# A change to a kernel

A Trainium2 kernel in raw Bass. Each change is traced through the code before it is run; then its result is given, and at the end why.

## The inputs

From the reference program:

~~~python
kernel_name = 'mk_prb_d2_jaxref_r8_0fd839'
~~~

The reference program's inputs, by name, type and shape:

~~~text
L0_attn_x: float32 [8, 512, 128]
L0_attn_W_qkv: float32 [128, 384]
L0_attn_W_proj: float32 [128, 128]
L0_attn_b_proj: float32 [128]
L0_attn_lambda_q1: float32 [4]
L0_attn_lambda_k1: float32 [4]
L0_attn_lambda_q2: float32 [4]
L0_attn_lambda_k2: float32 [4]
L0_attn_subln_w: float32 [8]
L0_ffn_weight: float32 [128, 128]
L0_ffn_bias: float32 [128]
L1_attn_w_qkv: float32 [128, 384]
L1_attn_w_proj: float32 [128, 128]
L1_ffn_k0: bool [256, 512]
L1_ffn_k1: bool [512, 512]
L1_ffn_k2: bool [512, 128]
L1_ffn_s0: float32 []
L1_ffn_s1: float32 []
L1_ffn_s2: float32 []
~~~

## The kernel

This version passes the check below. Parts that the changes do not touch are left out, as marked.

~~~python
from contextlib import ExitStack
import numpy as np
import concourse.bass as bass
from concourse import mybir
ALU = mybir.AluOpType
ACT = mybir.ActivationFunctionType
AX = mybir.AxisListType
F32 = mybir.dt.float32
F32R = mybir.dt.float32r
BF16 = mybir.dt.bfloat16
I32 = mybir.dt.int32
U8 = mybir.dt.uint8
P = 128
NSEQ, N, D = 8, 512, 128
T = N // P
H, HD = 16, 8
STEPS = 16
PARTS = 2
RING = 4
DQK = (4, 8)
MAPS = (2, 1)
ROWS = tuple(PARTS * PARTS * d for d in DQK)
THIRDS = 3
THIRD_ROWS = 8 * DQK[0]
Q_PLACES = ((0, slice(0, 3)), (1, slice(3, 6)), (2, slice(6, 7)))
K_PLACES = ((0, slice(0, 7, 3)), (1, slice(1, 5, 3)), (2, slice(2, 6, 3)))
LAST_PLACE, LAST_PART = 7, (2, 1)
TILES = 4
TILE_ROWS = 32
HEADS = (2 * H, H)
SCALE = (4 ** -0.5, 8 ** -0.5)
BOUND = (60.0, 84.0)
NORM_LIMIT = tuple(b * b * (1 - 2.0 ** -6) for b in BOUND)
VW = HD + 1
VHEAD = 2 * VW
VROW = (H - 1) * VHEAD + 32 + 2
FF = 512
NF = FF // P
BLOCK = 32
FP6_MAX = 7.5
SCALE_EPS = 1e-30
EPS = 1e-5
FLT_MAX = float(np.finfo(np.float32).max)
SQUARE_CLAMP = 2e19
LAMBDA_INIT = 0.8 - 0.6 * float(np.exp(-0.3 * 12))
RSQRT_SEED = float(0x5F3759DF)
NEWTON = 3
RSQRT_OPS = 2 + 3 * NEWTON
RSQRT_HALF = 2 + 3
WARM = 60
WARM_AGAIN = 16
ORDER = ([("A", 0), ("B", 0), ("A", 1), ("B", 1), ("C", 0)] + [(kind, b - (kind == "C")) for b in range(2, 6) for kind in "ABC"]
         + [("A", 6), ("B", 6), ("A", 7), ("B", 7), ("C", 5), ("C", 6), ("C", 7)])
UNITS = len(ORDER)
INDEX = {unit: u for u, unit in enumerate(ORDER)}
TAKER = dict(x_t0="dve", x_t1="dve", q0="dve", k0="dve", v0="dve", q1="dve", k1="dve", v1="dve",
             qk_norm1="dve", w_t="dve", quant_mm="dve",
             project0="dve", project1="dve", ff0="act", ff1="act", ff1_b="act", ff2="act", ff2_b="act", ff_t="dve",
             fast="dve")
PE_ONLY = ("ff1", "ff2")
PROLOGUE = [*(("norm0", 0, part) for part in range(5)), ("fast_cols", 0), ("x_t0", 0), ("bound0", 0),
            ("fast", 0, "q", 0), ("fast", 0, "q", 1), ("fast", 0, "k", 0), ("q0", 0), ("k0", 0), ("exact0", 0)]
FAST = (("q", 0), ("q", 1), ("k", 0), ("k", 1))
IN_BRANCH = (*(("fast", 0, *f) for f in FAST[:3]), ("q0", 0), ("k0", 0))
OWN_BANK = {("fast", 0, "q", 0): 4, ("fast", 0, "q", 1): 2, ("fast", 0, "k", 0): 5, ("q0", 0): None}
FIRST = [
    {0: [("v0", 0)], 1: [("fast", 0, "k", 1)], 3: [("setup", 0)], 5: [("quant", 0, 0), ("quant", 0, 1)],
     6: [("quant", 0, 2), ("quant", 0, 3), ("quant", 0, 4), ("quant", 0, 5)], 9: [("take", 0, "A", 0)],
     10: [("quant", 0, 6), ("quant_w", 0), ("norm0", 1, 0)], 12: [("norm0", 1, 1)], 13: [("w_t", 0), ("norm0", 1, 2)],
     14: [("quant_mm", 0), ("norm0", 1, 3)],
     15: [("norm0", 1, 4), ("x_t0", 1), ("regroup", 0, "A", 0), ("take", 0, "A", 1), ("regroup", 0, "A", 1)]},
    {0: [("lambda", 0)], 1: [("bias", 0), ("q0", 1)], 3: [("quant", 1, 0)], 4: [("quant", 1, 1), ("quant", 1, 2)], 5: [("k0", 1)],
     6: [("quant", 1, 3)], 7: [("quant", 1, 4), ("v0", 1)], 9: [("exact0", 1), ("take", 0, "B", 0)],
     10: [("regroup", 0, "B", 0), ("quant", 1, 5)], 11: [("quant", 1, 6)], 12: [("bias", 1)],
     13: [("quant_mm", 1), ("norm0", 2, 0), ("norm0", 2, 1)], 14: [("norm0", 2, 2), ("norm0", 2, 3)], 15: [("take", 0, "B", 1)]},
    {1: [("norm0", 2, 4), ("regroup", 0, "B", 1)], 2: [("x_t0", 2), ("combine", 0, 0), ("combine", 0, 1)],
     3: [("q0", 2), ("combine", 0, 2), ("combine", 0, 3), ("combine", 0, 4)], 4: [("k0", 2)], 5: [("combine", 0, 5)],
     6: [("out_t0", 0)], 7: [("exact0", 2)], 8: [("project0", 0), ("norm1", 0, 0)],
     9: [("take", 1, "A", 0), ("norm1", 0, 1), ("norm1", 0, 2), ("norm1", 0, 3)], 11: [("norm1", 0, 4), ("regroup", 1, "A", 0)],
     12: [("x_t1", 0)], 13: [("q1", 0)], 14: [("rope", 0, "q", 0), ("ff0", 0, 0)], 15: [("rope", 0, "q", 1), ("k1", 0)]},
    {0: [("take", 1, "A", 1), ("rope", 0, "k", 0)], 2: [("rope", 0, "k", 1), ("ff0", 0, 1)], 3: [("qk_norm1", 0)], 4: [("v1", 0)],
     5: [("exact1", 0), ("ff0", 0, 2)], 6: [("ff0", 0, 3)], 8: [("ff1", 0, 0)], 9: [("regroup", 1, "A", 1), ("take", 1, "B", 0)],
     10: [("regroup", 1, "B", 0)], 11: [("ff1_b", 0, 0)], 13: [("quant", 2, 0), ("quant", 2, 1), ("quant", 2, 2)],
     14: [("quant", 2, 3), ("quant", 2, 4), ("ff1", 0, 1)], 15: [("quant", 2, 5), ("quant", 2, 6)]},
    {0: [("ff1_b", 0, 1)], 1: [("ff1", 0, 2), ("take", 1, "B", 1), ("ff1_b", 0, 2)], 2: [("regroup", 1, "B", 1)],
     3: [("bias", 2), ("combine", 1, 0), ("combine", 1, 1), ("combine", 1, 2)], 4: [("quant_mm", 2)], 5: [("combine", 1, 3)],
     6: [("ff1", 0, 3), ("combine", 1, 4), ("ff1_b", 0, 3), ("combine", 1, 5), ("out_t0", 1)], 9: [("take", 0, "C", 0), ("v0", 2)],
     10: [("regroup", 0, "C", 0), ("project0", 1), ("norm1", 1, 0)], 11: [("norm1", 1, 1), ("norm1", 1, 2), ("norm1", 1, 3)],
     12: [("norm1", 1, 4), ("ff2", 0), ("ff2_b", 0)], 14: [("x_t1", 1)], 15: [("ff_t", 0)]},
]
LOOP = [
    {0: [("ff0", -1, 0)], 1: [("take", -2, "C", 1), ("ff0", -1, 1)], 2: [("regroup", -2, "C", 1), ("q1", -1)],
     4: [("rope", -1, "q", 0), ("rope", -1, "q", 1), ("ff0", -1, 2)], 5: [("out_t1", -2), ("k1", -1)],
     7: [("rope", -1, "k", 0), ("rope", -1, "k", 1), ("v1", -1)], 9: [("take", 0, "A", 0), ("qk_norm1", -1)], 10: [("ff0", -1, 3)],
     11: [("regroup", 0, "A", 0), ("project1", -2)], 12: [("exact1", -1)], 13: [("ff1", -1, 0), ("ff1_b", -1, 0), ("norm0", 1, 0)],
     14: [("ff1", -1, 1), ("norm0", 1, 1)], 15: [("ff1_b", -1, 1), ("norm0", 1, 2)]},
    {0: [("ff1", -1, 2), ("norm0", 1, 3)], 1: [("take", 0, "A", 1), ("norm0", 1, 4), ("ff1_b", -1, 2)],
     2: [("regroup", 0, "A", 1), ("x_t0", 1)], 3: [("quant", 1, 0)], 4: [("q0", 1)],
     5: [("quant", 1, 1), ("quant", 1, 2), ("quant", 1, 3)], 6: [("ff1", -1, 3), ("quant", 1, 4)], 7: [("ff1_b", -1, 3)],
     9: [("take", 0, "B", 0), ("k0", 1), ("quant", 1, 5)], 10: [("quant", 1, 6)], 11: [("regroup", 0, "B", 0)],
     12: [("bias", 1), ("quant_mm", 1)], 14: [("exact0", 1), ("ff2", -1)]},
    {1: [("take", 0, "B", 1), ("ff2_b", -1)], 2: [("regroup", 0, "B", 1)], 3: [("combine", 0, 0)], 4: [("v0", 1), ("combine", 0, 1)],
     5: [("combine", 0, 2), ("combine", 0, 3)], 6: [("ff_t", -1)], 7: [("combine", 0, 4)], 8: [("combine", 0, 5), ("out_t0", 0)],
     9: [("take", -1, "C", 0), ("regroup", -1, "C", 0), ("project0", 0), ("norm1", 0, 0)], 11: [("norm1", 0, 1), ("norm1", 0, 2)],
     13: [("norm1", 0, 3), ("norm1", 0, 4)], 14: [("x_t1", 0)]},
]
LAST = [
    {0: [("ff0", 5, 0)], 1: [("take", 4, "C", 1), ("ff0", 5, 1)],
     2: [("regroup", 4, "C", 1), ("q1", 5), ("rope", 5, "q", 0), ("rope", 5, "q", 1)], 3: [("out_t1", 4)], 4: [("ff0", 5, 2)],
     5: [("k1", 5)], 7: [("rope", 5, "k", 0), ("project1", 4)], 8: [("rope", 5, "k", 1), ("take", 6, "A", 0)], 9: [("ff0", 5, 3)],
     10: [("v1", 5)], 11: [("qk_norm1", 5)], 12: [("regroup", 6, "A", 0)],
     13: [("exact1", 5), ("ff1", 5, 0), ("ff1_b", 5, 0), ("norm0", 7, 0)], 14: [("norm0", 7, 1), ("ff1", 5, 1), ("norm0", 7, 2)],
     15: [("ff1_b", 5, 1)]},
    {0: [("ff1", 5, 2), ("norm0", 7, 3)], 1: [("take", 6, "A", 1), ("norm0", 7, 4), ("ff1_b", 5, 2)],
     2: [("regroup", 6, "A", 1), ("x_t0", 7), ("quant", 7, 0)], 3: [("quant", 7, 1)],
     4: [("q0", 7), ("quant", 7, 2), ("quant", 7, 3), ("quant", 7, 4), ("quant", 7, 5)], 6: [("ff1", 5, 3)],
     7: [("ff1_b", 5, 3), ("k0", 7)], 8: [("bias", 7)], 10: [("quant", 7, 6)], 11: [("take", 6, "B", 0), ("regroup", 6, "B", 0)],
     12: [("exact0", 7), ("v0", 7)], 14: [("ff2", 5)]},
    {0: [("ff2_b", 5)], 1: [("take", 6, "B", 1)], 2: [("regroup", 6, "B", 1), ("v_move", 5), ("combine", 6, 0)],
     3: [("combine", 6, 1), ("combine", 6, 2), ("ff_t", 5)], 4: [("combine", 6, 3)],
     5: [("combine", 6, 4), ("quant_mm", 7), ("combine", 6, 5)], 6: [("out_t0", 6)], 7: [("project0", 6), ("norm1", 6, 0)],
     9: [("take", 7, "A", 0)], 10: [("norm1", 6, 1), ("norm1", 6, 2), ("norm1", 6, 3)], 11: [("norm1", 6, 4)],
     12: [("regroup", 7, "A", 0), ("x_t1", 6)], 13: [("q1", 6)], 14: [("rope", 6, "q", 0), ("rope", 6, "q", 1), ("ff0", 6, 0)],
     15: [("k1", 6)]},
    {0: [("take", 7, "A", 1), ("regroup", 7, "A", 1)], 1: [("v1", 6)], 2: [("rope", 6, "k", 0), ("rope", 6, "k", 1), ("ff0", 6, 1)],
     4: [("qk_norm1", 6)], 5: [("ff0", 6, 2)], 6: [("exact1", 6), ("ff0", 6, 3)], 8: [("ff1", 6, 0)],
     9: [("take", 7, "B", 0), ("ff1_b", 6, 0)], 10: [("regroup", 7, "B", 0), ("ff1", 6, 1)], 12: [("ff1_b", 6, 1)],
     13: [("ff1", 6, 2)], 14: [("ff1_b", 6, 2)], 15: [("ff1", 6, 3), ("ff1_b", 6, 3)]},
    {1: [("take", 7, "B", 1), ("regroup", 7, "B", 1), ("ff2", 6), ("ff2_b", 6)],
     2: [("v_move", 6), ("combine", 7, 0), ("combine", 7, 1)], 3: [("combine", 7, 2), ("combine", 7, 3)],
     4: [("combine", 7, 4), ("combine", 7, 5), ("ff_t", 6)], 5: [("out_t0", 7)], 6: [("project0", 7), ("norm1", 7, 0)],
     7: [("norm1", 7, 1)], 8: [("norm1", 7, 2)], 9: [("take", 5, "C", 0)],
     10: [("norm1", 7, 3), ("norm1", 7, 4), ("regroup", 5, "C", 0)], 11: [("x_t1", 7)], 12: [("q1", 7)],
     13: [("rope", 7, "q", 0), ("rope", 7, "q", 1), ("ff0", 7, 0)], 14: [("k1", 7), ("rope", 7, "k", 0)]},
    {1: [("take", 5, "C", 1), ("v1", 7)], 2: [("rope", 7, "k", 1), ("regroup", 5, "C", 1)], 3: [("qk_norm1", 7)], 4: [("out_t1", 5)],
     5: [("project1", 5)], 6: [("ff0", 7, 1)], 7: [("ff0", 7, 2)], 8: [("exact1", 7), ("take", 6, "C", 0)], 9: [("ff0", 7, 3)],
     10: [("regroup", 6, "C", 0)], 11: [("ff1", 7, 0), ("ff1_b", 7, 0)], 14: [("ff1", 7, 1), ("ff1_b", 7, 1)]},
    {1: [("take", 6, "C", 1)], 2: [("regroup", 6, "C", 1)], 3: [("out_t1", 6), ("project1", 6)], 6: [("ff1", 7, 2), ("ff1_b", 7, 2)],
     7: [("ff1", 7, 3), ("ff1_b", 7, 3)], 9: [("ff2", 7), ("take", 7, "C", 0)], 10: [("regroup", 7, "C", 0)], 12: [("ff2_b", 7)],
     15: [("ff_t", 7)]},
]
EPILOGUE = [("take", 7, "C", 1), ("regroup", 7, "C", 1), ("out_t1", 7), ("project1", 7)]
def of_body(table, b):
    return {s: [(name, b + off, *args) for name, off, *args in items] for s, items in table.items()}
TABLE = [*FIRST, *(of_body(table, b) for b in range(2, 6) for table in LOOP), *LAST]
LAST_JOB = EPILOGUE[-1]
def is_job(item):
    return item[0] in TAKER and item[0] not in PE_ONLY
class Plan:
    def __init__(self):
        self.made, self.taken, self.before = {}, {}, {}
        n, last = dict(dve=0, act=0), None
        for item in [*PROLOGUE, *(item for table in TABLE for s in range(STEPS) for item in table.get(s, [])), *EPILOGUE]:
            own_bank = item in OWN_BANK
            if item[0] in TAKER or item[0] in ("exact0", "exact1"):
                self.before[item] = None if own_bank else last
            if is_job(item):
# ... lines 158 to 162 left out
PLAN = Plan()
# ... lines 164 to 177 left out
    def pairs(self, s):
        return [(2 * (self.first_step + s) + half) % 3 for half in range(2)]
    def slot(self, s):
        return (self.first_step + s) % 3
def values_free(layer, b):
    U = Unit(INDEX["C" if layer else "A", b])
    earlier = [u for u in range(U.u) if Unit(u).v == U.v]
    return STEPS * (earlier[-1] + 1) if earlier else 0
def rows(ap, n):
    return ap.unsqueeze(len(ap.shape)).broadcast_to(list(ap.shape) + [n])
def two_layers(nc, x_in, w_qkv0, w_proj0, b_proj0, lq1, lk1, lq2, lk2, subln, w_ffn0, b_ffn0,
               w_qkv1, w_proj1, k0, k1, k2, s0, s1, s2, rope, out):
    with ExitStack() as ctx:
        def sb(name, shape, dt):
            return ctx.enter_context(nc.sbuf_tensor(name, shape, dt))
        def sem(name):
            return ctx.enter_context(nc.semaphore(name))
        ps_s = ctx.enter_context(nc.psum_tensor("ps_s", [P, 6, N], F32))
        ps_pv = ctx.enter_context(nc.psum_tensor("ps_pv", [P, N], F32))
        ps_misc = ctx.enter_context(nc.psum_tensor("ps_misc", [P, N], F32))
# ... lines 198 to 250 left out
        q_blk = sb("q_blk", [P, 3, N // BLOCK], F32)
        fast = sb("fast", [P, 38], F32)
        fast_low, fast_sign, fast_ones = fast[:, 32:34], fast[:, 34:36], fast[:, 36:38]
        fast_w, fast_hi = tmp[:, 2, :], h0_lo
        recip = sb("recip", [P, N // BLOCK, 2], F32)
# ... lines 256 to 264 left out
        parts_dram = nc.dram_tensor("parts_dram", [1 + NSEQ, 2, 4 * P, N], F32, kind="Internal").ap()
        thirds_dram = nc.dram_tensor("thirds_dram", [NSEQ - 1, 2, 8 * P, N], BF16, kind="Internal").ap()
# ... lines 267 to 272 left out
        fast_rounded = sem("fast_rounded")
# ... lines 274 to 311 left out
        job_made = sem("job_made")
# ... lines 313 to 318 left out
        qk_loaded = dict(A0=sem("qk_loaded_a0"), B0=sem("qk_loaded_b0"), A=sem("qk_loaded_a"), B=sem("qk_loaded_b"),
                         C=sem("qk_loaded_c"), D=sem("qk_loaded_d"))
# ... lines 321 to 332 left out
        LN_OPS = 7 + RSQRT_OPS
        SPLIT_OPS = 2
        ROPE_OPS = 3
        QUANT_OPS, QUANT_W_OPS = 15, 13
        QUANT_AT = (0, 4, 5, 7, 9, 11, 13, 15)
        COMBINE_OPS = 7 + RSQRT_OPS
        SHIFT_OPS, SHIFT_ADDED = (3, 1, 1), 3
        BOUND_OPS, BOUND0_OPS = 8, 5
        GEN_HEADS = (HEADS[0], HEADS[1], HEADS[0])
        GEN_MADE = tuple(n * T + 1 for n in GEN_HEADS)
        GEN_USES = (HEADS[0] * T + 1, HEADS[1] * T + 8, HEADS[0] * T + 14)
        W_DMAS, FF_DMAS = 20, 5
        SETUP_OPS = 23
        FAST_OPS = 6
        K_ONES = 16 * 2 * TILES
        FIRST_WRITTEN = 16 * PARTS
        LOADED = 16 * 2 * TILES
        SHIFTED = 16 * PARTS
        THIRD_OPS = 2
        THIRDS_WRITTEN = 16 * MAPS[0] * (THIRDS + 1)
        def loaded(U):
            return LOADED * (U.times + 1) - (16 * TILES if U.u == 0 else 0)
        def general(layer, b):
            return (1, b) if layer == 1 else (0, 0) if b == 0 else (2, b - 1)
        TAKEN = dict(dve=job_taken, act=job_taken_act)
        def wait(eng, s, value):
            if value > 0:
                eng.wait_ge(s, value)
        def wait_taken(eng, item):
            e, n = PLAN.taken[item]
            eng.wait_ge(TAKEN[e], n)
        def own_instruction(eng):
            eng.sem_inc(waits_passed, 1)
        def operands(U):
            q, k = (q_c, k_c) if U.layer == 1 or U.first else (q_ab, k_ab)
            return q, k, (4 if U.stack in ("A0", "B", "D") else 0), 4
        def flag_of(layer, b):
            p = 1 + b if layer == 1 else 0
            return flags[0:1, p:p + 1]
        def bank_of(item):
            if item in OWN_BANK:
                return ps_pv[:] if OWN_BANK[item] is None else ps_s[:, OWN_BANK[item], :]
            return ps_misc[:]
        def parts_of(layer, b, i):
            return parts_dram[1 + b if layer == 1 else 0, i].rearrange("(s a p) n -> s a p n", s=MAPS[layer], a=PARTS * PARTS)
        def thirds_of(b, i):
            return thirds_dram[b - 1, i].rearrange("(s a p) n -> s a p n", s=MAPS[0], a=8)
# ... lines 380 to 392 left out
        def write_last(eng, b):
            eng.wait_ge(shift_ops[1], SHIFT_OPS[1] * (b + 1))
            own_instruction(eng)
            for i in range(2):
                eng.dma_start(parts_of(1, b, i)[0, 3], qk_parts[:, i, 1].bitcast(F32)).then_inc(parts_written[i], 16)
        def write_thirds(eng, b, i):
            times = 2 * (b - 1) + i + 1
            eng.wait_ge(thirds_made, THIRD_OPS * times)
            eng.wait_ge(rest_split, THIRD_OPS * times)
            own_instruction(eng)
            n = P // MAPS[0]
            for m in range(MAPS[0]):
                r = slice(n * m, n * (m + 1))
                for a, at in (Q_PLACES, K_PLACES)[i]:
                    dst = thirds_of(b, i)[m, at].rearrange("a p n -> p a n")
                    eng.dma_start(dst, qk_thirds[r, i, a].unsqueeze(1).broadcast_to([n, dst.shape[1], N])).then_inc(thirds_written[i], 16)
        def write_last_third(eng, b):
            eng.wait_ge(shift_ops[2], SHIFT_OPS[2] * b)
            own_instruction(eng)
            n = P // MAPS[0]
            for i in range(2):
                for m in range(MAPS[0]):
                    r = slice(n * m, n * (m + 1))
                    eng.dma_start(thirds_of(b, i)[m, LAST_PLACE], qk_thirds[r, i, LAST_PART[i]]).then_inc(thirds_written[i], 16)
        def parts_done(times):
            return 16 * (PARTS + 1) * times
# ... lines 419 to 443 left out
        def clear_shift(eng, U, first):
            slot, n = operands(U)[2:]
            for i in range(PARTS):
                eng.dma_start(q_c[ROWS[0] + i::TILE_ROWS, slot + first:slot + n].bitcast(F32),
                              shifts[0:TILES * (n - first), i, :].bitcast(F32)).then_inc(shift_cleared[U.stack], 16)
        def spread_shift(eng, kind):
            h0 = H if kind == "B" else 0
            for i in range(PARTS):
                eng.dma_start(beside[kind][ROWS[0] + i::TILE_ROWS].bitcast(F32),
                              shifts[h0:h0 + H, i, :].bitcast(F32)).then_inc(shift_spread, 16)
        def unit(kind, b):
            return Unit(INDEX[kind, b])
        def x_of(b):
            return x_ring[:, b % RING]
        waiting_values = x_ring[:, 4 % RING]
        def own_values(place):
            return v_aug[:, place, :, 0:H * VHEAD].rearrange("p t (h e) -> p t h e", h=H)[:, :, :, VW:VW + HD]
# ... lines 461 to 467 left out
            def load_qk(U):
                load(sp, U, 0)
                load(sp, U, 1)
            def scores_done(U):
                sp.wait_ge(scores_made, 2 * U.first_step)
            def writes(layer, b):
                for i in range(2):
                    if layer == 0:
                        write_thirds(sp, b, i)
                    else:
                        write(sp, 1, b, i, [0], parts_written[i])
            def load_weights():
                sp.dma_start(w1_raw, w_qkv1[:, 0:2 * D]).then_inc(w_loaded, 16)
                sp.dma_start(w1_v[:], w_qkv1[:, 2 * D:3 * D]).then_inc(w_loaded, 16)
                sp.dma_start(wf_raw, w_ffn0).then_inc(w_loaded, 16)
                sp.dma_start(bias[:, 0, :], b_proj0.partition_broadcast(P)).then_inc(w_loaded, 16)
                sp.dma_start(bias[:, 1, :], b_ffn0.partition_broadcast(P)).then_inc(w_loaded, 16)
                for i, v in enumerate((lq1, lk1, lq2, lk2)):
                    sp.dma_start(lam_in[:, i, :], v.partition_broadcast(P)).then_inc(w_loaded, 16)
                for w, w_proj in ((wp0, w_proj0), (wp1, w_proj1)):
                    by_row = w_proj.rearrange("(a j e) d -> j a e d", j=4, e=HD)
                    for j in range(4):
                        sp.dma_start(w[32 * j:32 * j + 32, :], by_row[j]).then_inc(w_loaded, 16)
            def load_factors():
                for i, v in enumerate((s0, s1, s2)):
                    sp.dma_start(s_bc[:, i:i + 1], v.partition_broadcast(P)).then_inc(w_loaded, 16)
# ... lines 494 to 554 left out
        def _(pool):
# ... lines 556 to 568 left out
            nc.gpsimd.tensor_tensor(quant[:, 0:2 * D], w0_qk[:].rearrange("p i d -> p (i d)"), w0_qk[:].rearrange("p i d -> p (i d)"),
                                    ALU.mult).then_inc(w0_squared, 1)
            pool.dma_start(k0_u8, k0.rearrange("(a p) f -> p a f", p=P)).then_inc(ff_loaded, 16)
            pool.dma_start(k1_u8, k1.rearrange("(a p) f -> p a f", p=P)).then_inc(ff_loaded, 16)
            pool.dma_start(k2_u8, k2.rearrange("(a p) f -> p a f", p=P)).then_inc(ff_loaded, 16)
# ... lines 574 to 578 left out
            def load_x(b, loaded):
                pool.dma_start(x_of(b), x_dram[b].rearrange("p (t d) -> p t d", t=T)).then_inc(loaded, 16)
# ... lines 581 to 584 left out
            def split_xn(b):
                wait_taken(pool, ("x_t1", b))
                own_instruction(pool)
                nc.gpsimd.tensor_copy(xn_hi, xn_ts[1][:]).then_inc(xn_split, 1)
                pool.wait_ge(xn_split, 2 * b + 1)
                nc.gpsimd.tensor_tensor(xn_lo, xn_ts[1][:], xn_hi.bitcast(F32), ALU.subtract).then_inc(xn_split, 1)
            def split_rest(b, i):
                times = 2 * (b - 1) + i
                pool.wait_ge(thirds_made, THIRD_OPS * (times + 1))
                nc.gpsimd.tensor_copy(qk_thirds[:, i, 1], qk_rest[:]).then_inc(rest_split, 1)
                pool.wait_ge(rest_split, THIRD_OPS * times + 1)
                nc.gpsimd.tensor_tensor(qk_thirds[:, i, 2], qk_rest[:], qk_thirds[:, i, 1], ALU.subtract).then_inc(rest_split, 1)
            def store(b):
                if b == NSEQ - 1:
                    return
                wait_taken(pool, ("project1", b))
                own_instruction(pool)
                pool.dma_start(out[b].rearrange("(p t) d -> p t d", t=T), x_of(b)).then_inc(stored, 16)
            def load_next(b):
                if RING <= b < NSEQ:
                    pool.wait_ge(stored, 16 * (b - RING + 1))
                    load_x(b, x_loaded)
            def move_values(b):
                wait_taken(pool, ("v1", b))
                pool.wait_ge(pv_made, values_free(1, b))
                nc.gpsimd.tensor_copy(own_values(unit("C", b).v), waiting_values.rearrange("p t (h e) -> p t h e", h=H)).then_inc(v_moved, 1)
            def run(items):
                for name, b, *_ in items:
                    if name in ("q0", "k0") and b > 0:
                        split_rest(b, "qk".index(name[0]))
                    elif name == "v_move":
                        move_values(b)
                    elif name == "x_t1":
                        split_xn(b)
                        load_next(b + 2)
                    elif name == "project1":
                        store(b)
# ... lines 622 to 627 left out
        def _(act):
            def job(item):
                if not is_job(item) or PLAN.taken[item][0] != "act":
                    return
                name, b = item[:2]
                act.wait_ge(job_made, PLAN.made[item])
                if name in ("ff0", "ff1_b"):
                    wait(act, ff_split, 2 * (2 * NF * b + (0 if name == "ff0" else NF) + item[2]))
                    nc.scalar.activation(ff_out[:], ps_misc[:], ACT.Relu).then_inc(job_taken_act, 1)
                elif name == "ff2_b":
                    nc.scalar.mul(ff_out[:], ps_misc[:], small[:, 14:15]).then_inc(job_taken_act, 1)
# ... lines 639 to 645 left out
            def fast_weights(n):
                i, slot = "qk".index(FAST[n][0]), FAST[n][1]
                dst = fast_w[:, n * P:(n + 1) * P].rearrange("p (g r) -> p g r", g=TILES)[:, :, 0:ROWS[0]].rearrange("p g (a d) -> p g a d", d=DQK[0])
                src = w0_raw[:, i * D + slot * H:i * D + (slot + 1) * H].rearrange("p (g d) -> p g d", g=TILES)
                nc.scalar.copy(dst, src.unsqueeze(2).broadcast_to([P, TILES, PARTS * PARTS, DQK[0]])).then_inc(fast_w_made, 1)
# ... lines 651 to 660 left out
            act.wait_ge(fast_ops, FAST_OPS)
            for n, f in enumerate(FAST[:3]):
                act.wait_ge(job_made, PLAN.made["fast", 0, *f])
                i = "qk".index(f[0])
                nc.scalar.activation(fast_hi[:, n, :], bank_of(("fast", 0, *f)), ACT.Identity, bias=fast_ones[:, i:i + 1],
                                     scale=fast_sign[:, i:i + 1]).then_inc(fast_rounded, 1)
            for i, name in enumerate(("q0", "k0")):
                act.wait_ge(job_made, PLAN.made[name, 0])
                nc.scalar.copy(qk_parts[:, i, 0, :], bank_of((name, 0))).then_inc(first_hi, 1)
            for u in range(UNITS):
                U = Unit(u)
                for s in range(STEPS):
                    S = U.first_step + s
# ... lines 674 to 687 left out
        def _(pe):
            def transposes(dst, src):
                for t in range(T):
                    ins = nc.tensor.transpose(dst[:, t * P:(t + 1) * P], src(t), ident[:])
                return ins
            def in_columns(ps, w, x):
                for j in range(4):
                    c = slice(32 * j, 32 * j + 32)
                    ins = nc.tensor.matmul(ps[c, :], w[:, c], x, start=True, stop=True)
                return ins
            def products(ps, w, hi, lo, start, stop):
                nc.tensor.matmul(ps, w, hi, start=start, stop=False)
                return nc.tensor.matmul(ps, w, lo, start=False, stop=stop)
            def job(item):
                name, b, *args = item
                ps = bank_of(item)
                def after(*earlier):
                    wait_taken(pe, earlier)
# ... lines 706 to 714 left out
                elif name in ("x_t0", "x_t1"):
# ... lines 716 to 719 left out
                    else:
                        ins = transposes(ps, lambda t: xn[:, t, :])
                elif name == "fast":
                    after("x_t0", b)
                    pe.wait_ge(first_half, 1)
                    n = FAST.index(tuple(args))
                    pe.wait_ge(fast_w_made, n + 1)
                    ins = in_columns(ps, fast_w[:, n * P:(n + 1) * P], xn_t[:])
                elif name in ("q0", "k0", "q1", "k1"):
                    after("x_t" + name[1], b)
                    if item == ("q0", 0):
                        pe.wait_ge(w0_made, 4)
                    w = (w0_qk if layer == 0 else w1_qk)[:, 0 if name[0] == "q" else 1, :]
# ... lines 733 to 774 left out
            def heads_within(layer, b):
                if layer == 0:
                    pe.wait_ge(bound0_ops, BOUND0_OPS)
                else:
                    pe.wait_ge(bound_ops, BOUND_OPS * (b + 1))
                own_instruction(pe)
                return pe.value_load(flag_of(layer, b))
            def exact_max(layer, b, holds):
                ps = ps_misc[:]
                way, times = general(layer, b)
                n = GEN_HEADS[way]
                parts = THIRDS if way == 2 else PARTS
                qm, k = ((h0_hi, qk_parts), (h1_hi, qk_parts), (q_masked, qk_thirds))[way]
                with pe.If(holds != 32):
                    e, taken = PLAN.before[f"exact{layer}", b]
                    pe.wait_ge(TAKEN[e], taken)
                    base = GEN_USES[way] * times + 1
                    own_instruction(pe)
                    with pe.Fori(0, n) as j:
                        pe.wait_ge(gen_masked[way], n * times + j + 1)
                        for t in range(T):
                            pe.wait_ge(gen_taken[way], base + T * j + t)
                            for a in range(parts):
                                for c in range(parts):
                                    ins = nc.tensor.matmul(ps, qm[:, a, t * P:(t + 1) * P], k[:, 1, c, :],
                                                           start=a + c == 0, stop=a + c == 2 * parts - 2)
                            ins.then_inc(gen_made[way], 1)
                    pe.wait_ge(gen_taken[way], base + T * n + (0, 1, 1)[way])
                    transposes(ps, lambda t: row_wide[:, t] if way == 2 else row_max[:, t * 2 * H:t * 2 * H + P]).then_inc(gen_made[way], 1)
                    pe.wait_ge(gen_taken[way], base + GEN_USES[way])
                    if way == 0:
                        pe.wait_ge(shift_added, SHIFT_ADDED)
                with pe.Else():
                    pe.sem_inc(gen_made[way], GEN_MADE[way])
            def scores(U, s):
                S = U.first_step + s
                g, c = s // 4, s % 4
                q, k, slot0, _ = operands(U)
                n = U.rows
                wait(pe, exps_made, 2 * S - 1)
                for j in range(4):
                    h = 4 * g + j
                    row, slot = TILE_ROWS * (h % TILES), slot0 + h // TILES
                    bank = 2 * U.pairs(s)[j // 2] + j % 2
                    ins = nc.tensor.matmul(ps_s[:, bank, :], k[row:row + n, slot, c * P:(c + 1) * P], q[row:row + n, slot, :],
                                           start=True, stop=True)
                    if j % 2 == 1:
                        ins.then_inc(scores_made, 1)
            def pv(U, s):
                S = U.first_step + s
                g, c = s // 4, s % 4
                odd = g % 2
                pe.wait_ge(exps_made, 2 * S + 2)
                if s % 8 == 0:
                    wait(pe, pv_taken, 2 * U.u + s // 8)
                if s == 0:
                    wait_taken(pe, (f"v{U.layer}", U.b))
                    if U.layer == 1 and U.b in (5, 6):
                        pe.wait_ge(v_moved, U.b - 4)
                for j in range(4):
                    a = (4 * g + j) * VHEAD + (0 if odd else VW)
                    ins = nc.tensor.matmul(ps_pv[32 * j:32 * j + 32, :], v_aug[:, U.v, c, a:a + 32], probs[:, U.slot(s), j, :],
                                           start=c == 0 and not odd, stop=c == 3 and odd == 1)
                ins.then_inc(pv_made, 1)
            def run(items, holds=None):
                for item in items:
                    if item[0] in TAKER:
                        job(item)
                    elif item[0] in ("exact0", "exact1"):
                        exact_max(int(item[0][-1]), item[1], holds)
                    elif item[0] == "bound0":
                        pe.wait_ge(ones_made, 1)
                        pe.wait_ge(w0_squared, 1)
                        nc.tensor.matmul(ps_s[0:32, 3, 0:2 * D], ff_out[:, 0:32], quant[:, 0:2 * D], start=True, stop=True).then_inc(w0_summed, 1)
            def warm(n):
                for _ in range(n):
                    nc.tensor.transpose(ps_s[:, 0, 0:P], ident[:], ident[:])
            pe.wait_ge(pool_made, 2)
            warm(WARM)
            run(PROLOGUE[:-1])
            exact_max(0, 0, heads_within(0, 0))
            for u in range(UNITS):
                U = Unit(u)
                for s in range(STEPS):
                    if u == 0:
                        if s == 0:
                            warm(WARM_AGAIN)
                            wait_taken(pe, ("fast", 0, "k", 0))
                        elif s == 4:
                            wait_taken(pe, ("fast", 0, "k", 1))
                        elif s == 8:
                            pe.wait_ge(qk_loaded["A0"], loaded(U))
                            pe.wait_ge(first_k_loaded, 16 * TILES)
                            pe.wait_ge(k_ones_loaded, K_ONES)
                            pe.wait_ge(shift_cleared["A0"], SHIFTED)
                    elif s == 0:
                        pe.wait_ge(qk_loaded[U.stack], loaded(U))
                        if U.first:
                            pe.wait_ge(shift_cleared[U.stack], SHIFTED)
                    scores(U, s)
                    items = TABLE[u].get(s, [])
                    exact = items and items[0][0] in ("exact0", "exact1")
                    holds = heads_within(int(items[0][0][-1]), items[0][1]) if exact else None
                    if s >= 2:
                        pv(U, s - 2)
                    elif u > 0:
                        pv(Unit(u - 1), STEPS - 2 + s)
                    run(items, holds)
            for s in range(STEPS - 2, STEPS):
                pv(Unit(UNITS - 1), s)
            run(EPILOGUE)
        @block.vector
        def _(dve):
            last = []
            def settled():
                if last:
                    dve.wait_ge(*last)
            def rsqrt(v, y, a, b, yi, s, base, n, half):
                if half == 0:
                    dve.wait_ge(s, base + n)
                    nc.vector.tensor_scalar(yi, v.bitcast(I32), 1, None, ALU.logical_shift_right).then_inc(s, 1)
                    dve.wait_ge(s, base + n + 1)
                    nc.vector.tensor_scalar(y.bitcast(I32), yi, -1.0, RSQRT_SEED, ALU.mult, ALU.add).then_inc(s, 1)
                n += 2 if half == 0 else RSQRT_HALF
                for _ in range(1 if half == 0 else NEWTON - 1):
                    dve.wait_ge(s, base + n)
                    nc.vector.tensor_tensor(a, y, y, ALU.mult).then_inc(s, 1)
                    dve.wait_ge(s, base + n + 1)
                    nc.vector.scalar_tensor_tensor(b, a, -0.5, v, ALU.mult, ALU.mult).then_inc(s, 1)
                    dve.wait_ge(s, base + n + 2)
                    nc.vector.scalar_tensor_tensor(y, b, 1.5, y, ALU.add, ALU.mult).then_inc(s, 1)
                    n += 3
                return n
            def layer_norm(layer, b, part):
                ops, base = norm_ops[layer], b * LN_OPS
                xc = tmp[:, 0, :].rearrange("p (t d) -> p t d", t=T)
                sq = tmp[:, 1, :].rearrange("p (t d) -> p t d", t=T)
                st = [stat[:, i, 0:T] for i in range(6)]
                settled()
                if part == 0:
                    x = x_of(b)
                    if (layer, b) == (0, 1):
                        dve.wait_ge(x1_loaded, 16)
                    elif layer == 0 and b > 1:
                        dve.wait_ge(x_loaded, 16 * (max(b, RING - 1) - 1))
                    own_instruction(dve)
                    nc.vector.tensor_reduce(st[0], x, AX.X, ALU.add).then_inc(ops, 1)
                    dve.wait_ge(ops, base + 1)
                    nc.vector.tensor_scalar(st[1], st[0], 1.0 / D, None, ALU.mult).then_inc(ops, 1)
                    dve.wait_ge(ops, base + 2)
                    nc.vector.tensor_tensor(xc, x, rows(st[1], D), ALU.subtract).then_inc(ops, 1)
                    n = 3
                elif part == 1:
                    nc.vector.tensor_tensor(sq, xc, xc, ALU.mult).then_inc(ops, 1)
                    dve.wait_ge(ops, base + 4)
                    nc.vector.tensor_reduce(st[0], sq, AX.X, ALU.add).then_inc(ops, 1)
                    dve.wait_ge(ops, base + 5)
                    nc.vector.tensor_scalar(st[2], st[0], 1.0 / D, EPS, ALU.mult, ALU.add).then_inc(ops, 1)
                    n = 6
                elif part in (2, 3):
                    n = rsqrt(st[2], st[3], st[4], st[5], stat_i[:, 0:T], ops, base, 6, part - 2)
                else:
                    nc.vector.tensor_tensor(xn[:], xc, rows(st[3], D), ALU.mult).then_inc(ops, 1)
                    n = LN_OPS
                last[:] = ops, base + n
            def quantise(b, part):
                ops, base, F = (quant_ops, b * QUANT_OPS, N) if b is not None else (quant_w_ops, 0, D)
                nb = F // BLOCK
                amax, sc, r = (q_blk[:, i, 0:nb] for i in range(3))
                xs, p2, t = (tmp[:, i, 0:F] for i in range(3))
                x = quant[:] if b is not None else wf_raw
                blk = lambda a: a.rearrange("p (b e) -> p b e", e=BLOCK)
                done = [QUANT_AT[part] if b is not None else 0]
                settled()
                def step(ins):
                    ins.then_inc(ops, 1)
                    done[0] += 1
                    last[:] = ops, base + done[0]
                    dve.wait_ge(*last)
# ... lines 954 to 1013 left out
            def square(b, i):
                hi = qk_parts[:, i, 0, :].bitcast(F32)
                nc.vector.tensor_tensor(qk_sq[:, i, :], hi, hi, ALU.mult).then_inc(bound_ops, 1)
                last[:] = bound_ops, BOUND_OPS * b + i + 1
            finished = [0]
            def parts_free(b, i):
                if b == 0:
                    dve.wait_ge(first_written[i], FIRST_WRITTEN)
                    dve.wait_ge(second_written[i], FIRST_WRITTEN)
                else:
                    dve.wait_ge(parts_written[i], parts_done(b))
# ... lines 1025 to 1041 left out
            def split_ff(name, b, f):
                hi, lo = ((h0_hi, h0_lo) if name == "ff0" else (h1_hi, h1_lo))
                hi, lo = hi[:, f, :], lo[:, f, :]
                n = 2 * (2 * NF * b + (0 if name == "ff0" else NF) + f)
                wait_taken(dve, (name, b, f))
                settled()
                nc.vector.tensor_copy(hi, ff_out[:]).then_inc(ff_split, 1)
                dve.wait_ge(ff_split, n + 1)
                nc.vector.tensor_tensor(lo, ff_out[:], hi.bitcast(F32), ALU.subtract).then_inc(ff_split, 1)
                last[:] = ff_split, n + 2
            def job(item):
# ... lines 1053 to 1073 left out
                def taken(ins):
                    ins.then_inc(job_taken, 1)
                    last[:] = job_taken, n
# ... lines 1077 to 1080 left out
                elif name in ("x_t0", "x_t1"):
                    if item == ("x_t1", 0):
                        dve.wait_ge(shift_spread, 2 * SHIFTED)
                    taken(nc.vector.tensor_copy(xn_ts[layer][:], ps))
                elif name == "fast":
                    n, i = FAST.index(tuple(args)), "qk".index(args[0])
                    nc.vector.tensor_scalar(fast_hi[:, n, :], ps, fast_sign[:, i:i + 1], fast_ones[:, i:i + 1], ALU.mult,
                                            ALU.add).then_inc(fast_rounded, 1)
                    taken(fast_operand(n))
                elif name in ("q0", "k0", "q1", "k1"):
                    i = 0 if name[0] == "q" else 1
                    if layer == 0:
# ... lines 1093 to 1139 left out
            def fast_operand(n):
                i, slot = "qk".index(FAST[n][0]), FAST[n][1]
                dve.wait_ge(fast_rounded, n + 1)
                return nc.vector.scalar_tensor_tensor((q_c, k_c)[i][:, 4 + slot, :], bank_of(("fast", 0, *FAST[n])), fast_low[:, i:i + 1],
                                                      fast_hi[:, n, :].bitcast(F32), ALU.mult, ALU.add)
            def first_parts():
                for n in range(3):
                    fast_operand(n).then_inc(job_taken, 1)
                for i, name in enumerate(("q0", "k0")):
                    ps, (hi, lo) = bank_of((name, 0)), (qk_parts[:, i, a, :] for a in range(PARTS))
                    dve.wait_ge(job_made, PLAN.made[name, 0])
                    dve.wait_ge(first_hi, i + 1)
                    nc.vector.tensor_tensor(lo, ps, hi.bitcast(F32), ALU.subtract).then_inc(split_ops[0], SPLIT_OPS)
                    dve.wait_ge(split_ops[0], (i + 1) * SPLIT_OPS)
                    dve.sem_inc(job_taken, 1)
            def fast_columns():
                settled()
                nc.vector.tensor_reduce(fast[:, 0:32], ident[:].rearrange("p (g r) -> p r g", g=TILES), AX.X, ALU.add).then_inc(fast_ops, 1)
                dve.wait_ge(fast_ops, 1)
                nc.vector.tensor_reduce(fast_low[:, 0:1], fast[:, 8:16], AX.X, ALU.add).then_inc(fast_ops, 1)
                nc.vector.tensor_reduce(fast_low[:, 1:2], fast[:, 4:12], AX.X, ALU.add).then_inc(fast_ops, 1)
                nc.vector.memset(fast_ones[:, 0:1], 0.0).then_inc(fast_ops, 1)
                nc.vector.tensor_reduce(fast_ones[:, 1:2], fast[:, 16:18], AX.X, ALU.add).then_inc(fast_ops, 1)
                dve.wait_ge(fast_ops, 5)
                nc.vector.tensor_scalar(fast_sign, fast_low, -2.0, 1.0, ALU.mult, ALU.add).then_inc(fast_ops, 1)
                last[:] = fast_ops, FAST_OPS
# ... lines 1166 to 1179 left out
            def exact_first():
# ... lines 1181 to 1183 left out
                with dve.If(bound0_holds[0] != 32):
# ... lines 1185 to 1202 left out
                    for kind in "AB":
                        U = unit(kind, 0)
# ... lines 1205 to 1230 left out
                    def step(ins):
                        nonlocal done
                        ins.then_inc(gen_taken[2], 1)
                        done += 1
                        dve.wait_ge(gen_taken[2], done)
# ... lines 1236 to 1280 left out
                    def step(ins):
                        nonlocal done
                        ins.then_inc(gen_taken[1], 1)
                        done += 1
                        dve.wait_ge(gen_taken[1], done)
# ... lines 1286 to 1325 left out
            def add_bias(b):
                settled()
                two = bias[:, 0, :].unsqueeze(1).broadcast_to([P, T, D])
                nc.vector.tensor_tensor(x_of(b), x_of(b), two, ALU.add).then_inc(bias_added, 1)
                last[:] = bias_added, b + 1
            def take_pair(b, kind, pr):
                u = INDEX[kind, b]
                dve.wait_ge(pv_made, STEPS * u + 8 * (pr + 1))
                settled()
                nc.vector.transpose(pv_sb[:], ps_pv[:]).then_inc(pv_taken, 1)
                last[:] = pv_taken, 2 * u + pr + 1
            def regroup(b, kind, pr):
                G = 2 * INDEX[kind, b] + pr
                v = pv_sb[:].rearrange("p (c r) -> p c r", r=BLOCK)[:, :, 0:2 * VW].rearrange("p c (o e) -> p c o e", o=2)
                dst = heads[:, 0 if kind == "A" else 1].rearrange("p t d -> p (t d)")
                dst = dst.rearrange("p (c a o e) -> p a c o e", a=2, o=2, e=HD)[:, pr]
                settled()
                nc.vector.reciprocal(recip[:], v[:, :, :, HD]).then_inc(recip_ops, 1)
                dve.wait_ge(recip_ops, G + 1)
                nc.vector.tensor_tensor(dst, v[:, :, :, 0:HD], rows(recip[:], HD), ALU.mult).then_inc(regroup_ops, 1)
                last[:] = regroup_ops, G + 1
            def turn_out(layer, b):
                settled()
                src = quant[:] if layer == 0 else heads[:, 1].rearrange("p t d -> p (t d)")
                nc.vector.transpose(out_t[:], src).then_inc(out_made[layer], 1)
                last[:] = out_made[layer], b + 1
            done = [0]
            def setup(ins):
                ins.then_inc(setup_ops, 1)
                done[0] += 1
                last[:] = setup_ops, done[0]
            def setup_first():
                dve.wait_ge(pool_made, 2)
                for m in range(2):
                    setup(nc.vector.tensor_reduce(head_mask[:, m * H:(m + 1) * H].rearrange("p (g l) -> p g l", g=TILES),
                                                  ident[:].rearrange("p (s d g l) -> p s g l d", s=2, l=4, g=TILES)[:, m], AX.X, ALU.add))
                setup(nc.vector.tensor_reduce(head_mask[:, 32:48], ident[:].rearrange("p (d h) -> p h d", h=H), AX.X, ALU.add))
                settled()
                for m in range(2):
                    setup(nc.vector.tensor_copy(head_sel[:, m * H:(m + 1) * H], head_mask[:, 32:48]))
# ... lines 1366 to 1399 left out
            def setup_lambda():
                settled()
                dve.wait_ge(lam_exped, 1)
                setup(nc.vector.tensor_tensor(small[:, 6:7], small[:, 5:6], small[:, 4:5], ALU.subtract))
                settled()
                setup(nc.vector.tensor_scalar(small[:, 8:9], small[:, 6:7], LAMBDA_INIT, None, ALU.subtract))
                assert done[0] == SETUP_OPS, done[0]
            def run(items):
                for item in items:
# ... lines 1409 to 1417 left out
                    elif name == "combine":
                        combine(b, *args)
                    elif name in ("exact0", "exact1"):
                        (exact_max0 if name == "exact0" else exact_max1)(b)
                    elif name == "rope":
                        rope(b, *args)
# ... lines 1424 to 1450 left out
def rope_table():
    inv_freq = (1.0 / np.float32(10000.0) ** (np.arange(0, HD, 2, dtype=np.float32) / np.float32(HD))).astype(np.float32)
    token = (np.arange(P)[None, :] * T + np.arange(T)[:, None]).reshape(-1).astype(np.float32)
    angle = (token[None, :] * inv_freq[:, None]).astype(np.float32).astype(np.float64)
    table = np.stack([np.cos(angle), np.sin(angle)]).astype(np.float32)
    table = np.repeat(table, 2 * H, axis=1)
    even = np.arange(P) // H % 2 == 0
    table[1, even] = -table[1, even]
    return np.ascontiguousarray(table)
_INS = ['L0_attn_x', 'L0_attn_W_qkv', 'L0_attn_W_proj', 'L0_attn_b_proj', 'L0_attn_lambda_q1', 'L0_attn_lambda_k1',
        'L0_attn_lambda_q2', 'L0_attn_lambda_k2', 'L0_attn_subln_w', 'L0_ffn_weight', 'L0_ffn_bias', 'L1_attn_w_qkv',
        'L1_attn_w_proj', 'L1_ffn_k0', 'L1_ffn_k1', 'L1_ffn_k2', 'L1_ffn_s0', 'L1_ffn_s1', 'L1_ffn_s2', 'rope']
def kernel(**inputs):
# ... lines 1464 to 1468 left out
    given['L0_attn_subln_w'] = _np.tile(_np.asarray(given['L0_attn_subln_w']), H).reshape(P, 1)
# ... lines 1470 to 1473 left out
    for name in _INS:
        a = _np.ascontiguousarray(given[name])
        arrays[f"in_{name}_dram"] = a
        args.append(nc.dram_tensor(f"in_{name}_dram", a.shape, _mybir.dt.from_np(a.dtype), kind="ExternalInput").ap())
    out = nc.dram_tensor("out_0_dram", (NSEQ, N, D), _mybir.dt.float32, kind="ExternalOutput").ap()
# ... lines 1479 to 1482 left out
~~~

## The check

Each version is built for the chip and then run in the instruction-level simulator with its race detector on. The run must end, and the outputs must be finite and agree with the reference within bounds. A version can fail by a data race, a semaphore race, a deadlock, NaN or inf, wrong values, a read of memory that it has not written, or a refusal by the build. The simulator fills memory that was never written with NaN and refuses most reads of bytes that still belong to an earlier tile.

## Change 1, to the kernel above

~~~diff
--- before.py
+++ after.py
@@ -48,7 +48,6 @@
 RSQRT_OPS = 2 + 3 * NEWTON
 RSQRT_HALF = 2 + 3
 WARM = 60
-WARM_AGAIN = 16
 ORDER = ([("A", 0), ("B", 0), ("A", 1), ("B", 1), ("C", 0)] + [(kind, b - (kind == "C")) for b in range(2, 6) for kind in "ABC"]
          + [("A", 6), ("B", 6), ("A", 7), ("B", 7), ("C", 5), ("C", 6), ("C", 7)])
 UNITS = len(ORDER)
@@ -59,8 +58,8 @@
              fast="dve")
 PE_ONLY = ("ff1", "ff2")
 PROLOGUE = [*(("norm0", 0, part) for part in range(5)), ("fast_cols", 0), ("x_t0", 0), ("bound0", 0),
-            ("fast", 0, "q", 0), ("fast", 0, "q", 1), ("fast", 0, "k", 0), ("q0", 0), ("k0", 0), ("exact0", 0)]
-FAST = (("q", 0), ("q", 1), ("k", 0), ("k", 1))
+            ("fast", 0, "q", 0), ("fast", 0, "k", 0), ("fast", 0, "q", 1), ("q0", 0), ("k0", 0), ("exact0", 0)]
+FAST = (("q", 0), ("k", 0), ("q", 1), ("k", 1))
 IN_BRANCH = (*(("fast", 0, *f) for f in FAST[:3]), ("q0", 0), ("k0", 0))
 OWN_BANK = {("fast", 0, "q", 0): 4, ("fast", 0, "q", 1): 2, ("fast", 0, "k", 0): 5, ("q0", 0): None}
 FIRST = [
@@ -858,7 +857,6 @@
                 for s in range(STEPS):
                     if u == 0:
                         if s == 0:
-                            warm(WARM_AGAIN)
                             wait_taken(pe, ("fast", 0, "k", 0))
                         elif s == 4:
                             wait_taken(pe, ("fast", 0, "k", 1))
~~~

### Trace

1. The hunks, in order.
 - Hunk 1 deletes the constant `WARM_AGAIN`.
 - Hunk 2 swaps two entries in `PROLOGUE`, so the jobs run fast q 0, fast k 0, fast q 1, q0, k0. `FAST` becomes `(("q", 0), ("k", 0), ("q", 1), ("k", 1))`, and `IN_BRANCH` follows from it. `OWN_BANK` is unchanged: q 0 in bank 4, q 1 in bank 2, k 0 in bank 5 of `ps_s`.
 - Hunk 3 deletes `warm(WARM_AGAIN)` at u=0, s=0. Those were 16 transposes into `ps_s[:, 0, 0:P]`. The wait on fast k 0 stays.

2. Does any use of `WARM_AGAIN` remain? Its only printed use is the deleted call. `warm(WARM)` keeps its own constant, so no name is missing.

3. Do the indices still agree across engines? For n=1 (now k 0), `fast_weights(1)` takes i=1, slot=0 and writes within columns 128..255 of `fast_w`. PE uses `n = FAST.index(tuple(args))`, waits `fast_w_made` >= 2 and reads the same columns. ACT walks `FAST[:3]`, waits for each item's `PLAN.made`, and writes `fast_hi[:, 1, :]` from bank 5 with the k column of sign and ones. `fast_operand(1)` waits `fast_rounded` >= 2 and writes `k_c[:, 4, :]`. For n=2 the chain uses bank 2 and writes `q_c[:, 5, :]`. All four engines' tables derive from `FAST`, so values and slots match. The calls of `fast_weights` are left out.

4. Are the score operands ready? Unit A0 has slot0 = 4. Steps 0..3 have g=0 and read slot 4 of q and k, which need q 0 and k 0. Steps 4..7 read slot 5, which needs q 1 and k 1. At s=0 the wait is `wait_taken(pe, ("fast", 0, "k", 0))`, which follows q 0. At s=4 the wait is on k 1, taken after all three prologue fast jobs. The operand side holds, and this is evidently what the reorder aims at.

5. Is bank 2 free when the scores of step 0 write it? `pairs(0)` at first_step 0 gives (0, 1), so `bank = 2 * U.pairs(s)[j // 2] + j % 2` yields 0, 1, 2, 3 for j=0..3. Bank 2 is written by j=2. It holds the product of fast q 1, read by ACT into `fast_hi[:, 2, :]` and then by DVE in `fast_operand(2)`.

6. What orders those reads before the write? Before the change k 0 was third: in `first_parts` the third `job_taken` increment came after the bank 2 read, so PE's wait covered it. Now `first_parts` increments for q 0, k 0, q 1 in turn. The wait for k 0 is met one increment before `fast_operand(2)` finishes. Even ACT's rounding of n=2 need not have run.

7. Could another PE wait close it? `scores` has `wait(pe, exps_made, 2 * S - 1)`, which is -1 at S=0, and the helper skips values not above 0. The prologue jobs q0 and k0 do not obviously wait on q 1: q0 has its own bank with `before` None, and k0 uses `ps_misc`, whose predecessor by the printed plan loop should be x_t0, although the update of `last` is left out. `heads_within(0, 0)` waits `bound0_ops` >= 5; the bound code is left out, but its flag selects the DVE branch that `IN_BRANCH` indicates holds these takes. With the bound held, `exact_max` goes to `pe.Else()` and only increments `gen_made`. The s=4 wait comes too late.

8. Does the deletion of the warm-up matter? It wrote bank 0 only and carried no semaphore, so it ordered nothing. Without it PE reaches step 0 sooner, which brings the write nearer the reads.

9. What does the overlap mean on the machine? PE writes all 128 partitions of bank 2 across j=2 while ACT or DVE may still read them. The Trainium skill's page on PSUM says that a TensorE write and a ScalarE or VectorE read in the same bank and quadrant are not arbitrated, and must be guarded by a semaphore. A late read would also give score values in place of the q product.

10. Other banks: step 1 uses pairs 2 and 0, hence banks 4 and 5, whose q 0 and k 0 reads are covered by the k 0 wait. Only bank 2 is exposed.

11. Weighing: indices and operands hold, no wait loses its increment, and no deadlock appears. The unguarded write to bank 2 at step 0 against the reads for fast q 1 is the first fault met, and a race detector should report it whatever the timing. Wrong values would be only a consequence. The forecast is a data race.

Verdict before the run: it fails with a data race (chance of passing: 7 in 100).

### Result

The version failed with a data race.

~~~text
PsumBankConflict: PSUM bank conflict (core 0): PE WRITE(ps_s) and the earlier Activation READ(ps_s) both use PSUM bank 2, partitions 0-31, and nothing orders them: the earlier instruction is Activation instruction #20 and engine PE is only synchronized with Activation instructions through #19.
Prior Instruction I-865 : ACT Activation wait:S[job_made]>=4 out=[dt.float32r@h0_lo_set+1024:[[2048, 128], [1, 512]]] in=[dt.float32@ps_s_set+1024:[[3072, 128], [1, 512]], dt.float32@fast_set+36:[[38, 128], [1, 1]], dt.float32@fast_set+34:[[38, 128], [1, 1]], 0] func=ActivationFunctionType.Identity  update:S[fast_rounded]++1
Current Instruction I-3542 :  PE Matmult out=[dt.float32@ps_s_set+1024:[[3072, 128], [1, 512]]] in=[dt.float32r@q_c_set+264192:[[4096, 18], [1, 512]], dt.float32r@k_c_set+264192:[[4096, 18], [1, 128]]] start_tensor_calc=True stop_tensor_calc=True tile_size=(32, 128) tile_position=(64, 0) 
~~~

## Trying a fix

Steps 5 to 7 found it: Activation #20, I-865, reads bank 2 for fast q 1, while the k 0 wait orders PE only through #19 before I-3542. Putting q 0 in bank 2 and q 1 in bank 4 defers the extra wait to step 1.

~~~diff
--- before.py
+++ after.py
@@ -62,5 +62,5 @@
 FAST = (("q", 0), ("k", 0), ("q", 1), ("k", 1))
 IN_BRANCH = (*(("fast", 0, *f) for f in FAST[:3]), ("q0", 0), ("k0", 0))
-OWN_BANK = {("fast", 0, "q", 0): 4, ("fast", 0, "q", 1): 2, ("fast", 0, "k", 0): 5, ("q0", 0): None}
+OWN_BANK = {("fast", 0, "q", 0): 2, ("fast", 0, "q", 1): 4, ("fast", 0, "k", 0): 5, ("q0", 0): None}
 FIRST = [
     {0: [("v0", 0)], 1: [("fast", 0, "k", 1)], 3: [("setup", 0)], 5: [("quant", 0, 0), ("quant", 0, 1)],
@@ -859,4 +859,6 @@
                         if s == 0:
                             wait_taken(pe, ("fast", 0, "k", 0))
+                        elif s == 1:
+                            wait_taken(pe, ("fast", 0, "q", 1))
                         elif s == 4:
                             wait_taken(pe, ("fast", 0, "k", 1))
~~~

Step 0 writes banks 0 to 3; the k 0 take now covers q 0 in bank 2. Step 1 first writes bank 4, after the q 1 take, which itself follows ACT's rounding. That take depends on no score, so no deadlock should arise. Semaphore counts stay the same. The remaining risk is a left-out line that fixes a bank number. Chance of passing: 88 in 100.

The patched version passed the check.

The run confirms that the new banks and the wait at `s == 1` together remove the report, without the second warm-up; the patched version was not run on a chip. The patch cures the fault. The reordering stays, and before the scores of step 0 the wait is still the one for k 0. Neither hunk was tested alone, and no other printed place needs mending.

## Why change 1 failed

When another engine reads a PSUM bank that a job has filled, the next write to the same bank and quadrant must be ordered after every such read, here by a semaphore wait on PE. This rests on the message and the Trainium skill's PSUM page: the chip does not arbitrate, so overlapping accesses raise `PSUM_COLLISION` and reads return wrong data. A run on the chip could end so if timing lets them meet. Before the change, the k 0 take, then third, covered bank 2.

The trace in hindsight. Steps 5 and 6 decided it. Step 3 has a slip: "All four engines' tables derive from `FAST`"; the printed uses are on three engines, PE, ACT and DVE. The argument does not depend on it. Step 7 reasoned partly over left-out lines (the plan loop's update of `last`, and the bound code); the message settles that doubt, since it reports that nothing orders the two accesses. Step 8 is supported by the patched version, which passes without restoring the second warm-up. Step 10's banks 4 and 5 hold for the failing version's assignment; in the patched version bank 4 holds q 1, which the k 0 wait does not cover and the wait at `s == 1` does.

To carry over. When jobs that share a counting semaphore are reordered, recheck, for each PSUM bank they occupy, that the bank's next writer is still ordered after every read of it. Here that means that a wait which PE has passed by then reaches the count of the last take that reads the bank, or a later count.
